# A change to a kernel

A Trainium2 kernel in raw Bass. Each change is traced through the code before it is run; then its result is given, and at the end why.

## The kernel

This version passes the check below.

~~~python
from contextlib import ExitStack
import concourse.bass as bass
from concourse import mybir
from concourse.bass import IndirectOffsetOnAxis
P = 128
QUAD = 32
NQ = P // QUAD
HOT_ROWS = 1000
HOT_MAX = 8
HOT_PARTS = 125
def feature_order(table_rows):
    hot = [f for f, v in enumerate(table_rows) if v == HOT_ROWS][:HOT_MAX]
    return hot + [f for f in range(len(table_rows)) if f not in hot], len(hot)
def slots(features):
    return -(-features // NQ)
def dlrm_tower(nc, dense_t, ids, hot_ids, tables, w1p, w2, small, y):
    fp32 = mybir.dt.float32
    fp32r = mybir.dt.float32r
    i32 = mybir.dt.int32
    ALU = mybir.AluOpType
    ACT = mybir.ActivationFunctionType
    F = len(tables)
    ORDER, HOT = feature_order([tb.shape[0] for tb in tables])
    D = tables[0].shape[1]
    B = ids.shape[0]
    TILES = B // P
    DENSE = dense_t.shape[0]
    JQ = slots(F)
    H1, H2 = w2.shape
    C1, C2 = H1 // P, H2 // P
    HC = HOT_ROWS // HOT_PARTS
    GROUPS = [list(range(a, min(a + 4, F))) for a in range(HOT, F, 4)]
    NG = len(GROUPS)
    SETS = P // NQ
    WHOLE = [dict(j0=1, j1=F, sets=8, stride=P)]
    CUT = 20
    SPLIT = [dict(j0=1, j1=CUT, sets=8, stride=P), dict(j0=CUT, j1=F, sets=16, stride=QUAD)]
    def parts(t):
        return SPLIT if t == TILES - 1 else WHOLE
    def chunks(t, part):
        n = sum(SETS // x["sets"] for u in range(t) for x in parts(u))
        n += sum(SETS // x["sets"] for x in parts(t)[:parts(t).index(part)])
        return [(n + k, k * part["sets"]) for k in range(SETS // part["sets"])]
    def chunks_before(t):
        return sum(SETS // x["sets"] for u in range(t) for x in parts(u))
    with ExitStack() as ctx:
        def sb(name, shape, dt=fp32):
            return ctx.enter_context(nc.sbuf_tensor(name, shape, dt))
        def pb(name, shape):
            return ctx.enter_context(nc.psum_tensor(name, shape, fp32))
        def sem(name):
            return ctx.enter_context(nc.semaphore(name))
        ids_sb = sb("ids_sb", [P, TILES, F], i32)
        ident = sb("ident", [P, P])
        hot_row_i = sb("hot_row_i", [P, HC], i32)
        hot_row = sb("hot_row", [P, HC])
        hot_ids_sb = sb("hot_ids_sb", [HOT_PARTS, HOT, B], i32)
        table = sb("table", [HOT_PARTS, 2, HC, D])
        table_hi = sb("table_hi", [HOT_PARTS, 2, HC, D], fp32r)
        table_lo = sb("table_lo", [HOT_PARTS, 2, HC, D], fp32r)
        RING = 8
        onehot = sb("onehot", [HOT_PARTS, RING, B], fp32r)
        rows = sb("rows", [P, TILES, F - HOT, D])
        emb_t = sb("emb_t", [D, TILES, SETS, NQ, QUAD])
        pairs = sb("pairs", [P, 2, JQ, P])
        w1_sb = sb("w1_sb", [P, JQ, H1])
        w2_sb = sb("w2_sb", [P, C1, H2])
        small_sb = sb("small_sb", [P, C1 + 2 * C2])
        b1_sb, b2_sb, w3_sb = small_sb[:, :C1], small_sb[:, C1:C1 + C2], small_sb[:, C1 + C2:]
        h1 = sb("h1", [P, C1, P])
        h2 = sb("h2", [P, C2, P])
        y_sb = sb("y_sb", [1, B])
        rows_t_ps = [pb(f"rows_t_ps{k}", [P, 512]) for k in range(2)]
        gram_ps = [pb(f"gram_ps{k}", [P, 1024]) for k in range(2)]
        h1_ps = pb("h1_ps", [P, C1, P])
        h2_ps = pb("h2_ps", [P, 512])
        y_ps = h2_ps[0:1, C2 * P:(C2 + 1) * P]
        ids_in = sem("ids_in")
        hot_ids_in = [sem(f"hot_ids_in{k}") for k in range(2)]
        table_in = [sem(f"table_in{k}") for k in range(2)]
        dense_in = sem("dense_in")
        w1_in = sem("w1_in")
        w2_in = sem("w2_in")
        small_in = sem("small_in")
        ident_clear = sem("ident_clear")
        ident_ready = sem("ident_ready")
        hot_row_made = sem("hot_row_made")
        hot_row_ready = sem("hot_row_ready")
        table_hi_ready = sem("table_hi_ready")
        table_lo_ready = sem("table_lo_ready")
        onehot_ready = sem("onehot_ready")
        onehot_used = sem("onehot_used")
        hot_moved = sem("hot_moved")
        gathered = [[sem(f"gathered_{t}_{g}") for g in range(NG)] for t in range(TILES)]
        padded = sem("padded")
        rows_transposed = sem("rows_transposed")
        rows_moved = sem("rows_moved")
        gram_done = sem("gram_done")
        pairs_by_dve = sem("pairs_by_dve")
        pairs_by_act = sem("pairs_by_act")
        h1_done = sem("h1_done")
        h1_ready = sem("h1_ready")
        h2_done = sem("h2_done")
        h2_ready = sem("h2_ready")
        y_done = sem("y_done")
        y_ready = sem("y_ready")
        y_out = sem("y_out")
        HOT_LAG = HOT - NG
        def move_pairs(engine_copy, t, part, n, s0, quadrants):
            nj = part["j1"] - part["j0"]
            grams = gram_ps[n % 2][:, 0:part["sets"] * part["stride"]].rearrange("p (s x) -> p s x",
                                                                                  x=part["stride"])
            for q in quadrants:
                for r in range(NQ):
                    first = part["j0"] + (r - part["j0"]) % NQ
                    count = len(range(first, part["j1"], NQ))
                    x0 = q * nj + first - part["j0"]
                    src = grams[QUAD * q:QUAD * (q + 1), :, x0:x0 + NQ * (count - 1) + 1:NQ]
                    a = QUAD * q + s0
                    dst = pairs[QUAD * r:QUAD * (r + 1), t % 2, first // NQ:first // NQ + count,
                                a:a + part["sets"]]
                    last = engine_copy(dst, src.rearrange("p s j -> p j s"))
            return last
        DVE_QUADRANTS, ACT_QUADRANTS = (0, 1), (2, 3)
        def move_rows(engine_copy, t, g):
            places = GROUPS[g]
            k = len(places)
            n = t * NG + g
            dst = emb_t[:, t, :, :, places[0]:places[0] + k].rearrange("d s q f -> d f q s")
            src = rows_t_ps[n % 2][:, 0:k * P].rearrange("d (f q s) -> d f q s", f=k, q=NQ)
            engine_copy(dst, src).then_inc(rows_moved, 1)
        block = ctx.enter_context(nc.Block())
        @block.sync
        def _(sp):
            sp.dma_start(ids_sb[:], ids.rearrange("(t p) f -> p t f", p=P)).then_inc(ids_in, 16)
            def load_table(h):
                if h >= 2:
                    sp.wait_ge(table_hi_ready, h - 1)
                    sp.wait_ge(table_lo_ready, h - 1)
                sp.dma_start(table[:, h % 2], tables[ORDER[h]].rearrange("(p c) d -> p c d", c=HC)
                             ).then_inc(table_in[h % 2], 16)
            load_table(0)
            sp.dma_start(hot_ids_sb[:, 0, :], hot_ids[0:1, :].to_broadcast([HOT_PARTS, B])
                         ).then_inc(hot_ids_in[0], 16)
            sp.dma_start(hot_ids_sb[:, 1:, :].rearrange("p h b -> p (h b)"),
                         hot_ids[1:, :].rearrange("(o h) b -> o (h b)", o=1).to_broadcast(
                             [HOT_PARTS, (HOT - 1) * B])).then_inc(hot_ids_in[1], 16)
            load_table(1)
            sp.dma_start(small_sb[:], small).then_inc(small_in, 16)
            sp.wait_ge(padded, 1)
            for t in range(2):
                sp.dma_start(pairs[0:DENSE, t, 0, :], dense_t[:, t * P:(t + 1) * P]).then_inc(dense_in, 16)
            for h in range(2, HOT):
                load_table(h)
            sp.dma_start(w1_sb[:], w1p.rearrange("s p n -> p s n")).then_inc(w1_in, 16)
            sp.dma_start(w2_sb[:], w2.rearrange("(c p) n -> p c n", p=P)).then_inc(w2_in, 16)
            for t in range(2, TILES):
                sp.wait_ge(h1_done, t - 1)
                sp.wait_ge(dense_in, 16 * t)
                sp.dma_start(pairs[0:DENSE, t % 2, 0, :], dense_t[:, t * P:(t + 1) * P]).then_inc(dense_in, 16)
            sp.wait_ge(y_ready, TILES)
            sp.dma_start(y, y_sb[:]).then_inc(y_out, 16)
            sp.wait_ge(y_out, 16)
        @block.gpsimd
        def _(pool):
            nc.gpsimd.iota(hot_row_i[:], pattern=[[1, HC]], base=0, channel_multiplier=HC
                           ).then_inc(hot_row_made, 1)
            nc.gpsimd.memset(ident[:], 0.0).then_inc(ident_clear, 1)
            pool.wait_ge(ident_clear, 1)
            nc.gpsimd.affine_select(out=ident[:], in_=ident[:], compare_op=ALU.not_equal, fill=1.0, base=0,
                                    pattern=[[-1, P]], channel_multiplier=1).then_inc(ident_ready, 1)
            pool.wait_ge(ids_in, 16)
            for t in range(TILES):
                for g in range(NG):
                    for place in GROUPS[g]:
                        f = ORDER[place]
                        nc.gpsimd.indirect_dma_start(
                            rows[:, t, place - HOT, :], None, tables[f],
                            IndirectOffsetOnAxis(ap=ids_sb[:, t, f:f + 1], axis=0),
                        ).then_inc(gathered[t][g], 16)
        @block.tensor
        def _(pe):
            def transpose_rows(t, g):
                n = t * NG + g
                pe.wait_ge(gathered[t][g], 16 * len(GROUPS[g]))
                if n >= 2:
                    pe.wait_ge(rows_moved, n - 1)
                for k, place in enumerate(GROUPS[g]):
                    last = nc.tensor.transpose(rows_t_ps[n % 2][:, k * P:(k + 1) * P],
                                               rows[:, t, place - HOT, :], ident[:])
                last.then_inc(rows_transposed, 1)
            pe.wait_ge(ident_ready, 1)
            for h in range(HOT):
                pe.wait_ge(table_lo_ready, h + 1)
                if h >= 2:
                    pe.wait_ge(hot_moved, h - 1)
                for c in range(HC):
                    n = h * HC + c
                    pe.wait_ge(onehot_ready, n + 1)
                    for part in (table_hi, table_lo):
                        last = nc.tensor.matmul(gram_ps[h % 2][:, 0:B], part[:, h % 2, c, :], onehot[:, n % RING, :],
                                                start=(c == 0 and part is table_hi),
                                                stop=(c == HC - 1 and part is table_lo))
                    last.then_inc(onehot_used, 1)
                if h >= HOT_LAG:
                    transpose_rows(0, h - HOT_LAG)
            pe.wait_ge(hot_moved, HOT)
            pe.wait_ge(padded, 1)
            for t in range(TILES):
                if t >= 1:
                    for g in range(NG):
                        if GROUPS[g][0] < parts(t)[0]["j1"]:
                            transpose_rows(t, g)
                for part in parts(t):
                    late = [g for g in range(NG) if part["j0"] <= GROUPS[g][0] and part is not parts(t)[0]]
                    for g in late:
                        transpose_rows(t, g)
                    pe.wait_ge(rows_moved, t * NG + sum(g[0] < part["j1"] for g in GROUPS))
                    nj = part["j1"] - part["j0"]
                    for n, s0 in chunks(t, part):
                        if n >= 2:
                            pe.wait_ge(pairs_by_dve, n - 1)
                            pe.wait_ge(pairs_by_act, n - 1)
                        for s in range(part["sets"]):
                            four = emb_t[:, t, s0 + s, :, :]
                            a = s * part["stride"]
                            last = nc.tensor.matmul(gram_ps[n % 2][:, a:a + NQ * nj],
                                                    four.rearrange("d q f -> d (q f)"),
                                                    four[:, :, part["j0"]:part["j1"]], start=True, stop=True)
                        last.then_inc(gram_done, 1)
                    pe.wait_ge(pairs_by_dve, chunks(t, part)[-1][0] + 1)
                    pe.wait_ge(pairs_by_act, chunks(t, part)[-1][0] + 1)
                    if part is parts(t)[0]:
                        pe.wait_ge(dense_in, 16 * max(t + 1, 2))
                        if t == 0:
                            pe.wait_ge(w1_in, 16)
                        else:
                            pe.wait_ge(h1_ready, t)
                    for c in range(C1):
                        for s in range(part["j0"] // NQ, slots(part["j1"])):
                            last = nc.tensor.matmul(h1_ps[:, c, :], w1_sb[:, s, c * P:(c + 1) * P],
                                                    pairs[:, t % 2, s, :], start=(s == 0 and c == 0),
                                                    stop=(s == JQ - 1), skip_group_check=True)
                last.then_inc(h1_done, 1)
                pe.wait_ge(h1_ready, t + 1)
                if t == 0:
                    pe.wait_ge(w2_in, 16)
                    pe.wait_ge(small_in, 16)
                else:
                    pe.wait_ge(y_ready, t)
                for c in range(C2):
                    for k in range(C1):
                        last = nc.tensor.matmul(h2_ps[:, c * P:(c + 1) * P], w2_sb[:, k, c * P:(c + 1) * P],
                                                h1[:, k, :], start=(k == 0), stop=(k == C1 - 1))
                last.then_inc(h2_done, 1)
                pe.wait_ge(h2_ready, t + 1)
                for k in range(C2):
                    last = nc.tensor.matmul(y_ps, w3_sb[:, k:k + 1], h2[:, k, :],
                                            start=(k == 0), stop=(k == C2 - 1))
                last.then_inc(y_done, 1)
        @block.vector
        def _(dve):
            dve.wait_ge(hot_row_made, 1)
            nc.vector.tensor_copy(hot_row[:], hot_row_i[:]).then_inc(hot_row_ready, 1)
            dve.wait_ge(hot_row_ready, 1)
            for h in range(HOT):
                dve.wait_ge(hot_ids_in[min(h, 1)], 16)
                for c in range(HC):
                    n = h * HC + c
                    if n >= RING:
                        dve.wait_ge(onehot_used, n - RING + 1)
                    nc.vector.tensor_scalar(onehot[:, n % RING, :], hot_ids_sb[:, h, :],
                                            hot_row[0:HOT_PARTS, c:c + 1], None, ALU.is_equal
                                            ).then_inc(onehot_ready, 1)
                    if c == 0:
                        dve.wait_ge(table_hi_ready, h + 1)
                        nc.vector.tensor_tensor(table_lo[:, h % 2], table[:, h % 2],
                                                table_hi[:, h % 2].bitcast(fp32), ALU.subtract
                                                ).then_inc(table_lo_ready, 1)
                if h == 0:
                    nc.vector.memset(emb_t[:, :, :, :, F:QUAD].rearrange("d t s q f -> d (t s q) f"), 0.0)
                    nc.vector.memset(emb_t[:, TILES - 1, :, :, CUT:F], 0.0)
                    nc.vector.memset(pairs[:, :, 0, :], 0.0)
                    nc.vector.memset(pairs[:, :, JQ - 1, :], 0.0).then_inc(padded, 1)
                    dve.wait_ge(padded, 1)
            for t in range(TILES):
                if t >= 2:
                    dve.wait_ge(h1_done, t - 1)
                for part in parts(t):
                    if t >= 1:
                        for g in range(NG):
                            lo = 0 if part is parts(t)[0] else part["j0"]
                            if lo <= GROUPS[g][0] < part["j1"]:
                                dve.wait_ge(rows_transposed, t * NG + g + 1)
                                move_rows(nc.vector.tensor_copy, t, g)
                    for n, s0 in chunks(t, part):
                        dve.wait_ge(gram_done, n + 1)
                        move_pairs(nc.vector.tensor_copy, t, part, n, s0, DVE_QUADRANTS
                                   ).then_inc(pairs_by_dve, 1)
        @block.scalar
        def _(act):
            for h in range(HOT):
                act.wait_ge(table_in[h % 2], 16 * (h // 2 + 1))
                if h >= 2:
                    act.wait_ge(onehot_used, HC * (h - 1))
                nc.scalar.copy(table_hi[:, h % 2], table[:, h % 2]).then_inc(table_hi_ready, 1)
                if h == 0:
                    act.wait_ge(padded, 1)
                if h >= 1:
                    act_move_hot = h - 1
                    act.wait_ge(onehot_used, HC * h)
                    nc.scalar.copy(emb_t[:, :, :, :, act_move_hot].rearrange("d t s q -> d t q s"),
                                   gram_ps[act_move_hot % 2][:, 0:B].rearrange("d (t q s) -> d t q s", t=TILES, q=NQ)
                                   ).then_inc(hot_moved, 1)
                    if act_move_hot >= HOT_LAG:
                        act.wait_ge(rows_transposed, act_move_hot - HOT_LAG + 1)
                        move_rows(nc.scalar.copy, 0, act_move_hot - HOT_LAG)
            act.wait_ge(onehot_used, HC * HOT)
            nc.scalar.copy(emb_t[:, :, :, :, HOT - 1].rearrange("d t s q -> d t q s"),
                           gram_ps[(HOT - 1) % 2][:, 0:B].rearrange("d (t q s) -> d t q s", t=TILES, q=NQ)
                           ).then_inc(hot_moved, 1)
            act.wait_ge(rows_transposed, NG)
            move_rows(nc.scalar.copy, 0, NG - 1)
            act.wait_ge(small_in, 16)
            for t in range(TILES):
                if t >= 2:
                    act.wait_ge(h1_done, t - 1)
                for part in parts(t):
                    for n, s0 in chunks(t, part):
                        act.wait_ge(gram_done, n + 1)
                        move_pairs(nc.scalar.copy, t, part, n, s0, ACT_QUADRANTS).then_inc(pairs_by_act, 1)
                act.wait_ge(h1_done, t + 1)
                if t >= 1:
                    act.wait_ge(h2_done, t)
                for c in range(C1):
                    last = nc.scalar.activation(h1[:, c, :], h1_ps[:, c, :], ACT.Relu, bias=b1_sb[:, c:c + 1])
                last.then_inc(h1_ready, 1)
                act.wait_ge(h2_done, t + 1)
                if t >= 1:
                    act.wait_ge(y_done, t)
                for c in range(C2):
                    last = nc.scalar.activation(h2[:, c, :], h2_ps[:, c * P:(c + 1) * P], ACT.Relu,
                                                bias=b2_sb[:, c:c + 1])
                last.then_inc(h2_ready, 1)
                act.wait_ge(y_done, t + 1)
                nc.scalar.copy(y_sb[:, t * P:(t + 1) * P], y_ps).then_inc(y_ready, 1)
def kernel(**inputs):
    import numpy as np
    import concourse.bacc as bacc
    from concourse.bass_utils import run_bass_kernel_spmd
    F = inputs["ids"].shape[1]
    order, hot = feature_order([inputs[f"tbl_{f}"].shape[0] for f in range(F)])
    w1 = np.asarray(inputs["W_top1"])
    w1p = np.zeros((slots(F), NQ, QUAD, w1.shape[1]), w1.dtype)
    pair_row = np.zeros((F, F), int)
    i, j = np.triu_indices(F, k=1)
    pair_row[i, j] = pair_row[j, i] = np.arange(len(i))
    w1p[j // NQ, j % NQ, i] = w1[pair_row[np.asarray(order)[i], np.asarray(order)[j]]]
    w1p[0, 0, :w1.shape[0] - len(i)] = w1[len(i):]
    ids = np.asarray(inputs["ids"])
    laid = {"dense_t": np.ascontiguousarray(np.asarray(inputs["dense_ctx"]).T),
            "ids": np.ascontiguousarray(ids),
            "hot_ids": np.ascontiguousarray(ids.T[order[:hot]]),
            **{f"tbl_{f}": np.ascontiguousarray(inputs[f"tbl_{f}"]) for f in range(F)},
            "w1p": w1p.reshape(slots(F), P, -1),
            "w2": np.ascontiguousarray(inputs["W_top2"]),
            "small": np.concatenate([np.asarray(inputs[k]).reshape(-1, P)
                                     for k in ("b_top1", "b_top2", "W_top3")]).T.copy()}
    nc = bacc.Bacc("TRN2", target_bir_lowering=False, num_devices=1)
    ap = {k: nc.dram_tensor(k + "_dram", v.shape, mybir.dt.from_np(v.dtype), kind="ExternalInput").ap()
          for k, v in laid.items()}
    B = laid["ids"].shape[0]
    y = nc.dram_tensor("y_dram", (1, B), mybir.dt.float32, kind="ExternalOutput").ap()
    dlrm_tower(nc, ap["dense_t"], ap["ids"], ap["hot_ids"], [ap[f"tbl_{f}"] for f in range(F)], ap["w1p"],
               ap["w2"], ap["small"], y)
    r = run_bass_kernel_spmd(nc, [{k + "_dram": v for k, v in laid.items()}], core_ids=[0])
    return r.results[0]["y_dram"].reshape(B, 1)
~~~

## The check

Each version is built for the chip and then run in the instruction-level simulator with its race detector on. The run must end, and the outputs must be finite and agree with the reference within bounds. A version can fail by a data race, a semaphore race, a deadlock, NaN or inf, wrong values, a read of memory that it has not written, or a refusal by the build. The simulator fills memory that was never written with NaN and refuses most reads of bytes that still belong to an earlier tile.

## Change 1, to the kernel above

~~~diff
--- before.py
+++ after.py
@@ -6,7 +6,7 @@
 QUAD = 32
 NQ = P // QUAD
 HOT_ROWS = 1000
-HOT_MAX = 8
+HOT_MAX = 4
 HOT_PARTS = 125
 def feature_order(table_rows):
     hot = [f for f, v in enumerate(table_rows) if v == HOT_ROWS][:HOT_MAX]
@@ -34,7 +34,7 @@
     SETS = P // NQ
     WHOLE = [dict(j0=1, j1=F, sets=8, stride=P)]
     CUT = 20
-    SPLIT = [dict(j0=1, j1=CUT, sets=8, stride=P), dict(j0=CUT, j1=F, sets=16, stride=QUAD)]
+    SPLIT = WHOLE
     def parts(t):
         return SPLIT if t == TILES - 1 else WHOLE
     def chunks(t, part):
~~~

### Trace

1. The diff.
 - Hunk 1: `HOT_MAX` 8 to 4. It alters `HOT`, `ORDER`, `GROUPS`, `NG`, `HOT_LAG`, the shapes of `hot_ids_sb`, `hot_ids` and `rows`, the list `gathered`, and every loop over `HOT`.
 - Hunk 2: `SPLIT = WHOLE`. The last tile gets one part with `j0=1, j1=F, sets=8, stride=P`, so its chunk count, the `late` groups and the PE, DVE and ACT waits of that tile change.

2. Numbers. F is not printed, but `j0=CUT` with `j1=F` in the earlier split and `emb_t[..., CUT:F]` imply F above 20, and `F:QUAD` implies F at most 32. Before, `HOT` came from `[:HOT_MAX]`. If four or fewer tables had 1000 rows, hunk 1 would leave `HOT` unchanged; otherwise it is now 4. `GROUPS` runs `range(HOT, F, 4)`. With HOT = 4 and F = 26 the starts are 4, 8, 12, 16, 20, 24, so NG = 6. For any F of 21 or more, NG is at least 5.

3. Hunk 1, space and shapes. `rows` gains 4 places × TILES × D × 4 bytes per partition; `hot_ids_sb` loses 4 × B × 4 bytes, where B = 128 × TILES. As D is a partition count of `emb_t`, it is at most 128, so the gain does not exceed the loss. `hot_ids[1:, :]` has three rows and `laid["hot_ids"]` is cut by `order[:hot]` to match. One extra semaphore per tile in `gathered` stays small beside the 256 on the core, of which some are reserved.

4. Hunk 1, the derived constant. `HOT_LAG = HOT - NG` was 8 - 5 = 3 for F = 26. It is now 4 - 6 = -2. Who uses it: PE has `if h >= HOT_LAG: transpose_rows(0, h - HOT_LAG)`, and ACT has `if act_move_hot >= HOT_LAG:` with a wait and a `move_rows`. Does a negative lag still cover groups 0 to NG-1?
 - PE, h = 0: group 2. h = 1: group 3. h = 2: group 4. h = 3: group 5.
 - Groups 0 and 1 of tile 0 are transposed nowhere; the later loop does them only under `if t >= 1`.
 Indices stay inside `GROUPS`, so Python raises nothing.

5. Do the first trips on the machine get through? PE, h = 0: `table_lo_ready` ≥ 1 is met by DVE after ACT's first copy. The eight one-hot matmul pairs run and raise `onehot_used` to 8 (HC = 1000/125 = 8). Then `transpose_rows(0, 2)` has n = 2: it waits for `gathered[0][2]` ≥ 64, which Pool supplies, and then, as `if n >= 2`, for `rows_moved` ≥ n - 1 = 1.

6. Who can raise `rows_moved` to 1? Only `move_rows`. ACT, h = 0: it copies `table_hi` and waits on `padded`, which DVE gives after its memsets. ACT, h = 1: it copies the next table, waits `onehot_used` ≥ 8, moves hot 0, and, since 0 ≥ -2, waits `rows_transposed` ≥ 0 + 2 + 1 = 3 before `move_rows`. `rows_transposed` is raised only at the end of `transpose_rows`, by 1 a call, and PE has completed none: its value is 0. DVE's `move_rows` stands under `if t >= 1`, after its hot loop; that loop stalls once it needs `onehot_used` ≥ 9 for n = 16. So PE waits for ACT and ACT waits for PE.

7. Does the exact F matter? With F from 21 to 24, NG = 5 and the lag is -1. PE, h = 0, transposes group 1 (n = 1, no `rows_moved` wait), giving `rows_transposed` = 1. PE, h = 1, has n = 2 and waits `rows_moved` ≥ 1. ACT at h = 1 waits `rows_transposed` ≥ 2. The cycle is the same. With F above 28 the lag is -3: PE waits `rows_moved` ≥ 2 and ACT wants 4. The unchanged-`HOT` case from step 2 would need the earlier code to pass with a negative lag, which this trace rules out, so HOT is 4.

8. Hunk 2. For the last tile, `chunks` gives four of 8 sets, `late` is empty, and all groups fall below `parts(t)[0]["j1"]` = F. Each gram takes 4 × (F - 1), 100 for F = 26, of a stride of 128, and 8 × 128 fills the 1024 columns. The `CUT:F` memset is merely overwritten after DVE's own program point and `padded`. Nothing here fails by itself.

9. Is anything met before the cycle? Up to that point the hot loads, `onehot` ring and `gram_ps` alternation keep their waits: `onehot_used`, `hot_moved`, `table_hi_ready`. No output is produced. The stall holds on every schedule, as each side's increment lies behind its own wait. The untransposed groups 0 and 1 would be the next fault, but are never reached. The forecast is a deadlock between PE on `rows_moved` and ACT on `rows_transposed`.

Verdict before the run: it deadlocks (chance of passing: 2 in 100).

### Result

The version deadlocked.

~~~text
DeadlockException: Deadlock detected!
simulate(): machine quiescent with 23 timeline(s) still parked — deadlock:
  core 0 I-1209: parked on SemWait { wait: SyncWait { sync_type: semaphore, id: 143, ant_name: Some("rows_transposed"), wait_mode: sem_ge_imm, wait_value: Some(3), wait_reg: None }, receive_overhead_ns: 8 }
  core 0 I-1435: parked on SemWait { wait: SyncWait { sync_type: semaphore, id: 96, ant_name: Some("barrier_Pool_Activation_PE_DVE_SP_gather"), wait_mode: sem_ge_imm, wait_value: Some(4), wait_reg: None }, receive_overhead_ns: 8 }
  core 0 I-393: parked on SemWait { wait: SyncWait { sync_type: semaphore, id: 144, ant_name: Some("rows_moved"), wait_mode: sem_ge_imm, wait_value: Some(1), wait_reg: None }, receive_overhead_ns: 29 }
  core 0 I-70: parked on SemWait { wait: SyncWait { sync_type: semaphore, id: 148, ant_name: Some("h1_done"), wait_mode: sem_ge_imm, wait_value: Some(1), wait_reg: None }, receive_overhead_ns: 0 }
  core 0 I-981: parked on SemWait { wait: SyncWait { sync_type: semaphore, id: 116, ant_name: Some("onehot_used"), wait_mode: sem_ge_imm, wait_value: Some(9), wait_reg: None }, receive_overhead_ns: 7 }
[cut]
~~~

## Trying a fix

Steps 4 to 6 found this. `rows_moved` at 1 is PE's wait for group 2; `rows_transposed` at 3 is ACT's, so `HOT_LAG` is -2. `HOT_MAX = 4` set it off. The repair must start at group 0 on both engines and finish the remainder after their loops.

~~~diff
--- before.py
+++ after.py
@@ -106,5 +106,5 @@
         y_ready = sem("y_ready")
         y_out = sem("y_out")
-        HOT_LAG = HOT - NG
+        HOT_LAG = max(HOT - NG, 0)
         def move_pairs(engine_copy, t, part, n, s0, quadrants):
             nj = part["j1"] - part["j0"]
@@ -205,4 +205,6 @@
                 if h >= HOT_LAG:
                     transpose_rows(0, h - HOT_LAG)
+            for g in range(HOT - HOT_LAG, NG):
+                transpose_rows(0, g)
             pe.wait_ge(hot_moved, HOT)
             pe.wait_ge(padded, 1)
@@ -320,6 +322,7 @@
                            gram_ps[(HOT - 1) % 2][:, 0:B].rearrange("d (t q s) -> d t q s", t=TILES, q=NQ)
                            ).then_inc(hot_moved, 1)
-            act.wait_ge(rows_transposed, NG)
-            move_rows(nc.scalar.copy, 0, NG - 1)
+            for g in range(HOT - 1 - HOT_LAG, NG):
+                act.wait_ge(rows_transposed, g + 1)
+                move_rows(nc.scalar.copy, 0, g)
             act.wait_ge(small_in, 16)
             for t in range(TILES):
~~~

PE now transposes groups 0 to 3 in its loop and 4 and 5 after it; ACT moves 0 to 2, then 3 to 5. PE's wait for group n needs group n - 2 moved, and ACT needs only group n - 2 transposed for that, so no cycle remains. Both counters reach 6 before tile 1. The remaining risk is a fault in the unsplit last tile that the deadlock hid, but it follows the other tiles' path. A pass is likely. Chance of passing: 92 in 100.

The patched version passed the check.

The pass confirms that the cycle is gone and that all groups of tile 0 are transposed and moved in the simulator; the patched version was not run on a chip. The patch cures the fault and keeps both hunks of the change. The memset of `CUT:F` is left over: DVE's `move_rows` overwrites those places in the last tile.

## Why change 1 failed

The loops shifted by `HOT_LAG` visit every group of tile 0 only if that offset is not negative. `HOT_LAG = HOT - NG` carries that unstated condition, and before the change a larger `HOT`, with `NG` no greater than it, kept it true.

A chip would hang too (not run): the Trainium skill's page on debugging hangs lists an unsatisfiable set of semaphore waits as a usual cause.

The trace in hindsight. The forecast was right; steps 4 to 6 decided it. Step 2 worked with F = 26, and step 4 with eight hot tables before the change; neither number is printed; the result bears out `NG` 6, so F is 25 to 28, and the other ranges in step 7 do not apply. Step 8's view that the single-part last tile does no harm is borne out in the simulator by the patched version, which keeps `SPLIT = WHOLE`. The second fault named, groups 0 and 1 of tile 0 never transposed, is absent there: PE starts at group 0 and takes the remaining groups after its hot loop.

To carry over. When a constant changes from which a loop offset such as `HOT - NG` is derived, recompute the offset, check that it is not negative, and list which groups the shifted loops on each engine visit and the first semaphore values they wait for.
